# A change to a kernel

A Trainium2 kernel in raw Bass. Each change is traced through the code before it is run; then its result is given, and at the end why.

## The inputs

The reference program's inputs, by name, type and shape:

~~~text
L0_attn_x: float32 [8, 512, 128]
L0_attn_w_qkv: float32 [128, 3072]
L0_attn_w_out: float32 [1024, 128]
L0_attn_b_out: float32 [128]
L0_attn_ln_gamma: float32 [128]
L0_attn_ln_beta: float32 [128]
L0_ffn_gate_w: float32 [8, 128]
L0_ffn_w_up: float32 [8, 256, 128]
L0_ffn_w_down: float32 [8, 128, 256]
L0_ffn_expert_bias: float32 [8]
L1_attn_W_qkv: float32 [128, 3072]
L1_attn_b_qkv: float32 [3072]
L1_attn_W_out: float32 [1024, 128]
L1_attn_b_out: float32 [128]
L1_ffn_router_w: float32 [8, 128]
L1_ffn_wg: float32 [8, 128, 512]
L1_ffn_wu: float32 [8, 128, 512]
L1_ffn_wd: float32 [8, 512, 128]
~~~

## The kernel

This version passes the check below. Parts that the changes do not touch are left out, as marked.

~~~python
import numpy as np
import concourse.bass as bass
from concourse import mybir
from contextlib import ExitStack
P = 128
DIM = 128
BATCHES = 8
SEQ = 512
TILES_B = SEQ // P
TILES = BATCHES * TILES_B
INNER = 1024
GROUPS = INNER // P
N_GROUPS = BATCHES * GROUPS
EXPERTS = 8
TOP_K = 2
# ... lines 16 to 18 left out
CAP = int(1.25 * BATCHES * SEQ / EXPERTS)
SLOTS = EXPERTS * CAP
SLOT_TILES = CAP // P
SLOT_ROWS = SLOTS // P
# ... lines 23 to 29 left out
WIDTH = (32, 64)
WHEN = (
    dict(project=(-0.11, 0.67), maxima=(0.97, 1.82), rows=(1.85, 1.85), probs=(2.21, 3.17),
         last=(3.18, 3.24), mix=(3.51, 4.19), out=(4.24, 5.01), ahead=(-2.20, -0.56),
# ... lines 34 to 40 stand in the diff
C_IDENT = 0
C_BEFORE = C_IDENT + P
C_LOWER = C_BEFORE + P
C_SLOT0 = C_LOWER + EXPERTS * EXPERTS
C_SAME = C_SLOT0 + EXPERTS
C_COUNT = C_SAME + P
C_ROW = C_COUNT + P
C_WIDTH = C_ROW + 1
def constants():
    c = np.zeros((P, C_WIDTH), np.float32)
    c[:, C_IDENT:C_BEFORE] = np.eye(P)
    c[:, C_BEFORE:C_LOWER] = np.triu(np.ones((P, P)), 1)
    c[:, C_LOWER:C_SLOT0] = np.tril(np.ones((EXPERTS, EXPERTS)), -1).reshape(-1)
    c[:, C_SLOT0:C_SAME] = np.arange(EXPERTS) * CAP
    c[:, C_SAME:C_COUNT] = np.tile(np.eye(EXPERTS), (P // EXPERTS, P // EXPERTS))
    c[:, C_COUNT:C_ROW] = np.arange(P)
    c[:, C_ROW] = np.arange(P)
    return c
def program_order():
    order, streams = [], []
    def stream(part, at, calls, steps, start, end):
        streams.append((part, at, calls, steps, start, end))
    def flush():
        events = []
        for i, (part, at, calls, steps, start, end) in enumerate(streams):
# ... lines 66 to 69 left out
        events.sort(key=lambda e: e[:2])
        order.extend((part, *at) for _, _, part, at in events)
        streams.clear()
    def experts0(s, at, routed):
        stream("load0", (s,), 2, 2, at - 1, at + 0.9)
        for b in range(BATCHES):
            here = at + b * EXPERT_ROUNDS
# ... lines 77 to 80 left out
    def attention(l, at):
        heads = HEADS[l]
        stream("load_attention", (l,), 1, 1, at - GROUPS, at - GROUPS)
        def queue(part, numbers, calls, steps, n):
            start, end = WHEN[l][part]
            stream(part, numbers, calls, steps, at + n + start, at + n + end)
        for n in range(N_GROUPS):
# ... lines 88 to 94 left out
            if g == GROUPS - 1:
                queue("out", (l, b), 9, 12, n)
                if l == 0:
                    queue("finish", (b,), 1, 1, n)
# ... lines 99 to 107 stand in the diff
    experts0(0, 0, False)
    attention(0, at)
    experts0(1, at + N_GROUPS + OUT_OF_ATTENTION, True)
    flush()
    order.append(("experts1", 0))
    stream("fold", (), 1, 1, -GROUPS, -GROUPS)
# ... lines 114 to 122 stand in the diff
        self.places = list(places)
        self.busy = set()
        self.at, self.nth, self.number, self.former, self.current = {}, {}, {}, {}, {}
# ... lines 126 to 130 left out
        self.at[key] = place
# ... lines 132 to 134 left out
        self.current[place] = key
    def give(self, key):
        self.busy.remove(self.at[key])
class Engine:
    def __init__(self, queue):
        self.queue = queue
        self.seen = {}
    def wait_ge(self, semaphore, value):
        if self.seen.get(semaphore.name, 0) < value:
            self.queue.wait_ge(semaphore, value)
            self.seen[semaphore.name] = value
class Plan:
# ... lines 147 to 149 left out
        self.moments, self.xn, self.xt = Ring(range(3)), Ring(range(2)), Ring(range(3))
# ... lines 151 to 155 left out
        self.bank = {k: p for r in rings for k, p in r.at.items()}
        self.nth = {k: n for r in rings for k, n in r.nth.items()}
        self.fills, count = {}, dict.fromkeys(range(8), 0)
# ... lines 159 to 185 left out
    def route(self, s, b):
# ... lines 187 to 212 left out
    def rows(self, l, n):
# ... lines 214 to 228 left out
    def mix(self, l, n):
# ... lines 230 to 250 left out
        for _ in range(8):
# ... lines 252 to 254 left out
    def finish(self, b):
        self.moments.take(("y", b))
        yield
    def settle(self, b):
# ... lines 259 to 266 left out
    def experts1(self, s):
        self.once(self.other, ("weights", s))
        for bit in range(TOP_BIT, -1, -1):
# ... lines 270 to 274 left out
        def turn(e):
            for part in range(2):
                self.once(self.other, ("rows", s, e, part))
# ... lines 278 to 296 left out
def build(nc, x, w_qkv0, w_out0, b_out0, gamma0, beta0, gate0, up0, down0, bias0,
# ... lines 298 to 301 left out
    u32 = mybir.dt.uint32
# ... lines 303 to 305 left out
    AX = mybir.AxisListType
    T_, S_, V_, G_, Y_ = nc.tensor, nc.scalar, nc.vector, nc.gpsimd, nc.sync
    order = program_order()
    plan = Plan(order)
    bank, nth, fills = plan.bank, plan.nth, plan.fills
    with ExitStack() as ctx:
        def sb(name, shape, dt=fp32):
            return ctx.enter_context(nc.sbuf_tensor(name, shape, dt))
        def sem(name):
            return ctx.enter_context(nc.semaphore(name))
        def sems(name, n):
            return [sem(f"{name}{i}") for i in range(n)]
        X = sb("X", [P, TILES, DIM])
        cst = sb("cst", [P, C_WIDTH])
        ident = cst[:, C_IDENT:C_BEFORE]
        before = cst[:, C_BEFORE:C_LOWER]
        lower = cst[:, C_LOWER:C_SLOT0].rearrange("p (a e j) -> p a e j", a=1, e=EXPERTS)
        slot0 = cst[:, C_SLOT0:C_SAME].rearrange("p (a e) -> p a e", a=1)
        same_expert = cst[:, C_SAME:C_COUNT]
        count = cst[:, C_COUNT:C_ROW]
        row_number = cst[:, C_ROW:C_WIDTH]
        ones = sb("ones", [P, P])
        minus_half = sb("minus_half", [P, TILES_B])
        wqkv = sb("wqkv", [P, 3 * INNER])
        wout = sb("wout", [P, GROUPS, DIM])
        bqk = sb("bqk", [P, 2 * GROUPS])
        bv = sb("bv", [P, GROUPS])
        rows = sb("rows", [P, 4, DIM])
# ... lines 334 to 336 left out
        xn = [sb(f"xn{i}", [P, TILES_B, DIM]) for i in range(2)]
# ... lines 338 to 352 left out
        N_VALUES = 4
        values = [sb(f"values{i}", [P, TILES_B, P]) for i in range(N_VALUES)]
        N_PROB = 5
# ... lines 356 to 362 left out
        ARENA = 80 * 256
# ... lines 364 to 378 left out
        carve = Carve(ARENA - GROUPS * SEQ)
# ... lines 380 to 387 left out
        for at in (3 * TILE, IDLE * TILE):
            carve = Carve(at)
            hid0.append([carve(2, SEQ) for _ in range(3)])
        prob, total, inverse, weighted, mixed = [], [], [], [], []
        for heads in HEADS:
            carve = Carve()
            prob.append([carve(heads, SEQ) for _ in range(N_PROB)])
            total.append([carve(heads, SEQ) for _ in range(2)])
            inverse.append([carve(SEQ) for _ in range(2)])
            weighted.append([carve(SEQ) for _ in range(2)])
            mixed.append(carve(GROUPS, SEQ))
# ... lines 399 to 410 stand in the diff
        scan = [carve(2, TILES, EXPERTS) for _ in range(2)]
        tmp = [carve(TILES, EXPERTS) for _ in range(3)]
        weight_t = carve(TILES * EXPERTS)
        reach = carve(TILES * EXPERTS)
        thr, cand, bit_step = (carve(1) for _ in range(3))
# ... lines 416 to 427 stand in the diff
        assert carve.at <= KEEP
# ... lines 429 to 440 stand in the diff
        step_done = sem("step_done")
        constants_set = sem("constants_set")
        var_ready = sem("var_ready")
# ... lines 444 to 450 stand in the diff
        hot_used = sem("hot_used")
        high = sem("high")
        x_high, up_high = sem("x_high"), sem("up_high")
        squared = sem("squared")
        max_high = sem("max_high")
        spread = sem("spread")
        logits_exp = sem("logits_exp")
        rows_high = sem("rows_high")
        weights_high = sem("weights_high")
        normed = sem("normed")
        y_normed = sem("y_normed")
        inverted = sem("inverted")
        rstd_ready = sem("rstd_ready")
        summed = sem("summed")
        got_consts, got_small = sem("got_consts"), sem("got_small")
        got_x = sems("got_x", BATCHES)
        got_up, got_down, got_qkv = sem("got_up"), sem("got_down"), sem("got_qkv")
        stacked = sems("stacked", N_STACK)
# ... lines 469 to 476 stand in the diff
            return filled[bank[key]], fills[key]
        def read(key):
            return released[bank[key]], nth[key] + 1
# ... lines 480 to 494 left out
        for key, slot in plan.xn.at.items():
            if key[0] == "r":
                stores[key] = 16 * (sum(plan.xn.at[k] == slot for k in stores) + 1)
        def tokens_sent(key):
            return tokens_stored[plan.xn.at[key]], stores[key]
# ... lines 500 to 505 stand in the diff
            return OUT_EPS if key[0] == "y" else LN_EPS
        def standardised(key):
            return (y_normed, key[1] + 1) if key[0] == "y" else (normed, plan.xn.number[key] + 1)
# ... lines 509 to 540 left out
        def _(queue):
# ... lines 542 to 546 left out
            def three_products(out_ap, weights, moving):
                for i, (w, m) in enumerate(((0, 0), (0, 1), (1, 0))):
                    ins = T_.matmul(out_ap, weights[w], moving[m], start=i == 0, stop=i == 2)
                return ins
            def turn(out_ap, tiles):
                for t, tile in enumerate(tiles):
                    ins = T_.matmul(out_ap[:, t * P:(t + 1) * P], tile, ident, is_transpose=True)
                return ins
# ... lines 555 to 560 left out
            def logits(key, weights):
# ... lines 562 to 565 left out
                for t in range(TILES_B):
                    ins = T_.matmul(bk[:, t * EXPERTS:(t + 1) * EXPERTS], xT[i][:, t * P:(t + 1) * P], weights,
# ... lines 568 to 576 left out
            def route(s, b):
# ... lines 578 to 588 left out
            def compute0(s, b):
# ... lines 590 to 598 left out
                def down(e):
# ... lines 600 to 654 left out
            def weigh(l, n, kt):
# ... lines 656 to 661 left out
                for h in range(HEADS[l]):
                    c = slice(width * h, width * (h + 1))
                    ins = T_.matmul(bk[c, :], values[n % N_VALUES][:, kt, c],
# ... lines 665 to 684 left out
            def mix(l, n):
# ... lines 686 to 689 left out
                for h in range(HEADS[l]):
                    ins = T_.matmul(bk[width * h:width * (h + 1), :], ones[:, 0:width], total[l][i][:, h, :],
# ... lines 692 to 707 left out
            def project_out(l, b):
# ... lines 709 to 711 left out
                for t in range(TILES_B):
                    for g in range(GROUPS):
                        ins = T_.matmul(bk[:, t * P:(t + 1) * P], mixed[l][:, g, t * P:(t + 1) * P], wout[:, g, :],
# ... lines 715 to 719 left out
            def fold():
# ... lines 721 to 723 left out
                for g in range(GROUPS):
                    ins = T_.matmul(bk[:, 0:DIM], bv[:, g:g + 1].to_broadcast([P, P]), wout[:, g, :],
                                    start=g == 0, stop=g == GROUPS - 1)
                ins.then_inc(done, 1)
                yield
            def search(s):
                pe.wait_ge(routed, (s + 1) * BATCHES)
                bk, done = place(("weights", s))
                per_row = P // EXPERTS
                turn(bk, [W[:, i * per_row:(i + 1) * per_row, :].rearrange("p t e -> p (t e)")
                          for i in range(TILES // per_row)]).then_inc(done, 1)
# ... lines 735 to 740 left out
                T_.matmul(bk[:, 0:P], thr_wide, ident, is_transpose=True).then_inc(done, 1)
            def positions(s):
# ... lines 743 to 750 left out
                for j in range(n_all):
                    if j % step == 0:
                        pe.wait_ge(hot, (s * n_all + j) // step + 1)
                    ins = T_.matmul(bk[:, 0:2 * SLOT_ROWS], within_hot[j // step % 2][:, j % step, :],
                                    row_hot[:, j, :, :].rearrange("p x r -> p (x r)"), start=j == 0, stop=j == n_all - 1)
                    if j == n_all - 1:
                        ins.then_inc(done, 1)
                    elif j % step == step - 1:
                        ins.then_inc(hot_used, 1)
            def turn_gathered(s, e):
                i = e % 2
# ... lines 762 to 768 stand in the diff
                turn_gathered(s, 0)
                for e in range(EXPERTS):
                    i = e % 2
                    flat = halves[i].rearrange("p a b -> p (a b)")
                    h = hid1[i]
                    pe.wait_ge(*read(("rows", s, e, 1)))
# ... lines 775 to 786 left out
                    pe.wait_ge(*read(("wide", s, e, HID1 // P - 1, 1)))
                    pe.wait_ge(*experts_in(down_in, s, e, 16))
                    for part, (lo, hi) in enumerate(((0, 4), (4, SLOT_TILES))):
                        bk, done = place(("narrow", s, e, part))
                        for t in range(lo, hi):
                            for f in range(HID1 // P):
                                ins = T_.matmul(bk[:, (t - lo) * P:(t - lo + 1) * P], h[:, f, t * P:(t + 1) * P],
                                                wd[:, i, f, :], start=f == 0, stop=f == HID1 // P - 1)
                        ins.then_inc(done, 1)
# ... lines 796 to 800 left out
        def _(queue):
            act = Engine(queue)
            def fill_xt(key):
# ... lines 804 to 808 left out
                S_.activation(xT[i][:, :], psum[:, bank["norm", key], :], ACT.Copy).then_inc(
                    released[bank["norm", key]], 1)
            def standardise(key, to, sources, semaphore):
                i = plan.moments.at[key]
                act.wait_ge(rstd_ready, plan.moments.number[key] + 1)
                for t in range(TILES_B):
                    ins = S_.activation(to[:, t, :], sources[t], ACT.Identity, bias=shift[i][:, t:t + 1],
                                        scale=rstd[i][:, t:t + 1])
# ... lines 817 to 826 left out
            def settle(b):
# ... lines 828 to 862 left out
            def route(s, b):
# ... lines 864 to 925 left out
            def rows_of_maxima(l, n):
# ... lines 927 to 934 left out
            def probabilities(l, n):
                scale = float(WIDTH[l]) ** -0.5
                for kt in range(TILES_B):
# ... lines 938 to 944 left out
                    for h in range(HEADS[l]):
                        key = ("prob", l, n, kt, h)
                        act.wait_ge(*written(key))
                        S_.activation(prob[l][tile % N_PROB][:, h, :], psum[:, bank[key], :], ACT.Exp,
                                      scale=scale).then_inc(released[bank[key]], 1)
# ... lines 950 to 962 left out
            def mix(l, n):
# ... lines 964 to 976 left out
                S_.activation(r.rearrange("p (t h w) -> p t h w", t=TILES_B, h=HEADS[l]),
                              recips[n % 2][:, :, :].unsqueeze(3).to_broadcast([P, TILES_B, HEADS[l], WIDTH[l]]),
                              ACT.Copy).then_inc(spread, 1)
                yield
            def experts1(s):
                def turn_gathered(e):
# ... lines 983 to 988 left out
                    for part, (lo, hi) in enumerate(((0, 4), (4, SLOT_TILES))):
                        key = ("rows", s, e, part)
                        act.wait_ge(*written(key))
                        S_.activation(flat[:, lo * P:hi * P], psum[:, bank[key], 0:(hi - lo) * P],
                                      ACT.Copy).then_inc(rows_high, 1)
                def split_weights(e):
                    i = e % 2
                    act.wait_ge(*experts_in(gate_up_in, s, e, 32))
# ... lines 997 to 1000 left out
                    for j, w in enumerate((wg, wu)):
                        S_.activation(stack[i][:, 0, 2 * j, :], w[:, i, :], ACT.Copy).then_inc(weights_high, 1)
                split_weights(0)
                turn_gathered(0)
                for e in range(EXPERTS):
                    i = e % 2
                    for f in range(HID1 // P):
                        for half in range(2):
                            at = (e * HID1 // P + f) * 2 + half
                            key = ("gate", s, e, f, half)
                            if at >= 3:
                                old = divmod(at - 3, 2 * HID1 // P)
                                act.wait_ge(*read(("wide", s, old[0], *divmod(old[1], 2))))
# ... lines 1014 to 1016 left out
                            S_.activation(gated[at % 3], psum[:, bank[key], 0:HALF_CAP], ACT.Silu).then_inc(
                                released[bank[key]], 1)
                            if f == 0 and half == 0 and e + 1 < EXPERTS:
                                split_weights(e + 1)
# ... lines 1021 to 1032 stand in the diff
                             settle=settle, experts1=experts1))
        @block.vector
        def _(queue):
            dve = Engine(queue)
            counts = {}
            def tick(ins, semaphore=step_done):
                ins.then_inc(semaphore, 1)
                counts[semaphore.name] = counts.get(semaphore.name, 0) + 1
                return semaphore, counts[semaphore.name]
            def give(ins, key):
                ins.then_inc(released[bank[key]], 1)
                return read(key)
            x_done = [(got_x[b], 16) for b in range(BATCHES)]
            latest = {}
            def moments(key, sources):
# ... lines 1048 to 1050 left out
                st = [tick(V_.bn_stats(stats[i][:, t, :], sources[t])) for t in range(TILES_B)]
                for t in range(TILES_B):
                    dve.wait_ge(*st[t])
# ... lines 1054 to 1059 stand in the diff
                yield
            def ranks(value, rank):
                wide = [P, TILES_B, EXPERTS, EXPERTS]
                vj = value.unsqueeze(2).to_broadcast(wide)
# ... lines 1064 to 1069 left out
                dve.wait_ge(got_consts, 16)
# ... lines 1071 to 1077 left out
            def load0(s):
                yield
                for j, c in enumerate(range(0, UP0, SEQ)):
                    cols = slice(c, c + SEQ)
                    dve.wait_ge(up_high, s * UP0 // SEQ + j + 1)
# ... lines 1083 to 1086 left out
            def prepare0(s, b):
# ... lines 1088 to 1090 left out
                dve.wait_ge(x_high, s * BATCHES + b + 1)
# ... lines 1092 to 1097 left out
                dve.wait_ge(*read(("logit", key)))
# ... lines 1099 to 1109 left out
            def compute0(s, b):
# ... lines 1111 to 1122 left out
                def down(e):
# ... lines 1124 to 1127 left out
                    for t in range(TILES_B):
                        tile = b * TILES_B + t
                        ins = V_.scalar_tensor_tensor(
# ... lines 1131 to 1221 left out
            def project_out(l, b):
# ... lines 1223 to 1240 left out
            def finish(b):
# ... lines 1242 to 1244 left out
            def settle(b):
# ... lines 1246 to 1262 left out
            def route(s, b):
                key, here = ("r", s, b), slice(b * TILES_B, (b + 1) * TILES_B)
# ... lines 1265 to 1271 left out
                if "route" in latest:
                    dve.wait_ge(*latest["route"])
# ... lines 1274 to 1279 left out
                dve.wait_ge(logits_exp, s * BATCHES + b + 1)
# ... lines 1281 to 1286 left out
                if s == 0:
                    dve.wait_ge(*read(("out", 0, BATCHES - 1)))
# ... lines 1289 to 1295 left out
                a = tick(V_.tensor_scalar(r_sel[:, :], r_sel[:, :], TOPW_EPS, None, ALU.add))
                dve.wait_ge(*a)
                a = tick(V_.reciprocal(r_inv[:, :], r_sel[:, :]))
                dve.wait_ge(*a)
# ... lines 1300 to 1315 stand in the diff
                key = ("weights", s)
                dve.wait_ge(*region_free(s))
                dve.wait_ge(*written(key))
                c = give(V_.tensor_copy(weight_t, psum[:, bank[key], 0:TILES * EXPERTS]), key)
                dve.wait_ge(got_consts, 16)
# ... lines 1321 to 1340 left out
            def positions(s):
# ... lines 1342 to 1379 left out
                m0, m1, m2 = tmp
# ... lines 1381 to 1390 left out
                for k in range(TOP_K):
# ... lines 1392 to 1394 left out
                    dve.wait_ge(*a)
                    a = tick(V_.tensor_reduce(kept_k[:, k, :], m1, AX.X, ALU.add))
                    dve.wait_ge(*a)
# ... lines 1398 to 1413 stand in the diff
                a = tick(V_.tensor_tensor(slot_row, slot_k, within, ALU.subtract))
                dve.wait_ge(*a)
                a = tick(V_.tensor_scalar(kept_k, kept_k, -float(OUTSIDE), float(OUTSIDE), ALU.mult, ALU.add))
# ... lines 1417 to 1423 left out
                a = tick(V_.tensor_tensor(hot_rows, count[:, 0:SLOT_ROWS].unsqueeze(1).to_broadcast(shape),
                                          slot_row.rearrange("p k t -> p (k t)").unsqueeze(2).to_broadcast(shape),
                                          ALU.is_equal))
                dve.wait_ge(*a)
# ... lines 1428 to 1434 stand in the diff
                within_flat = within.rearrange("p k t -> p (k t)")
                for j in range(0, n_all, step):
                    part = [P, step, P]
                    dve.wait_ge(*a)
                    if j >= 2 * step:
                        dve.wait_ge(hot_used, s * (n_all // step - 1) + j // step - 1)
                    tick(V_.tensor_tensor(within_hot[j // step % 2], count.unsqueeze(1).to_broadcast(part),
# ... lines 1442 to 1456 stand in the diff
                        give(V_.tensor_tensor(flat[:, CAP + lo * P:CAP + hi * P], psum[:, bank[key], 0:(hi - lo) * P],
                                              flat[:, lo * P:hi * P].bitcast(fp32), ALU.subtract), key)
                def split_weights(e):
# ... lines 1460 to 1468 left out
                for e in range(EXPERTS):
                    if e >= 2:
                        dve.wait_ge(*written(("narrow", s, e - 2, 1)))
                    for f in range(HID1 // P):
                        for half in range(2):
                            at = (e * HID1 // P + f) * 2 + half
                            key = ("wide", s, e, f, half)
                            dve.wait_ge(*read(("gate", s, e, f, half)))
# ... lines 1477 to 1482 left out
                        turn_gathered(e + 1)
                yield
# ... lines 1485 to 1491 stand in the diff
            pool = Engine(queue)
            def invert_deviation(key):
# ... lines 1494 to 1496 left out
                G_.tensor_scalar(rstd[i][:, :], mv[i][:, :, 1], eps_of(key), None, ALU.add).then_inc(inverted, 1)
                pool.wait_ge(inverted, 3 * at + 1)
                G_.tensor_tensor(rstd[i][:, :], rstd[i][:, :], minus_half[:, :], ALU.pow).then_inc(inverted, 1)
                pool.wait_ge(inverted, 3 * at + 2)
                G_.tensor_tensor(shift[i][:, :], mv[i][:, :, 0], rstd[i][:, :], ALU.mult).then_inc(inverted, 1)
                pool.wait_ge(inverted, 3 * at + 3)
                G_.tensor_scalar(shift[i][:, :], shift[i][:, :], -1.0, None, ALU.mult).then_inc(rstd_ready, 1)
# ... lines 1504 to 1508 left out
            def probabilities(l, n):
                heads = HEADS[l]
                to = total[l][n % 2]
                for kt in range(TILES_B):
# ... lines 1513 to 1515 left out
                    if kt:
                        old = prob[l][(tile - 1) % N_PROB] if kt == 1 else to
                        pool.wait_ge(*read(("prob", l, n, kt, heads - 1)))
# ... lines 1519 to 1524 left out
                        for h in range(heads):
                            ins = G_.tensor_tensor(to[:, h, :], old[:, h, :], prob[l][tile % N_PROB][:, h, :], ALU.add)
                        ins.then_inc(summed, 1)
                        yield
# ... lines 1529 to 1566 stand in the diff
            def load(to, of, semaphore):
                Y_.dma_start(to, of).then_inc(semaphore, 16)
            def load0(s):
                if s:
                    sp.wait_ge(*last_value(0, BATCHES - 1))
                    for slot in (IDLE, IDLE + 1):
                        for event in idle_tile(slot):
                            sp.wait_ge(*event)
# ... lines 1575 to 1579 left out
            def load_attention(l):
                if l:
                    sp.wait_ge(*written(("narrow", 0, EXPERTS - 1, 1)))
                    sp.wait_ge(*written(("out", 0, BATCHES - 1)))
# ... lines 1584 to 1586 left out
            def project(l, n):
# ... lines 1588 to 1590 left out
                if stack_free(l, n):
                    sp.wait_ge(*stack_free(l, n))
                for w in "qk":
                    sp.wait_ge(*read((w, l, n)))
# ... lines 1595 to 1601 left out
            def rows_of_maxima(l, n):
                s, i, st = n % N_STACK, n % 2, stack[n % N_STACK]
                at, slot = PARTS[l][-1][1], PARTS[l][-1][3]
                sp.wait_ge(*read(("top", l, n)))
# ... lines 1606 to 1610 left out
            def route(s, b):
                key = ("r", s, b)
                i = plan.xn.at[key]
                yield
                sp.wait_ge(normed, plan.xn.number[key] + 1)
# ... lines 1616 to 1622 stand in the diff
                    i = e % 2
                    load(wg[:, i, :], wg1[:, e, :], gate_up_in[i])
                    load(wu[:, i, :], wu1[:, e, :], gate_up_in[i])
                def load_down(e):
                    load(wd[:, e % 2, :, :], wd1[:, e, :, :], down_in[e % 2])
                if s:
                    sp.wait_ge(*last_value(1, BATCHES - 1))
                else:
                    sp.wait_ge(*written(("down", 1, BATCHES - 1, EXPERTS - 1)))
# ... lines 1632 to 1634 left out
                for e in range(EXPERTS):
                    if e == 0:
                        sp.wait_ge(weights_low, s * EXPERTS * 2 + 2)
                        load_gate_up(2)
# ... lines 1639 to 1653 stand in the diff
            load(gate_b[:, :], bias0.partition_broadcast(P), got_small)
            load(gate_w[:, :], gate0, got_small)
            load(router_w[:, :], router1, got_small)
            load(bqk[:, :], b_qk1, got_small)
            load(bv[:, :], b_v1, got_small)
            for b in range(1, BATCHES):
# ... lines 1660 to 1673 stand in the diff
    a = {
        "x": f["L0_attn_x"],
        "w_qkv0": f["L0_attn_w_qkv"],
# ... lines 1677 to 1695 left out
def kernel(**inputs):
# ... lines 1697 to 1700 left out
    for name, a in lay_out(inputs).items():
        arrays[f"in_{name}"] = a
        args[name] = nc.dram_tensor(f"in_{name}", a.shape, mybir.dt.from_np(a.dtype),
                                    kind="ExternalInput").ap()
# ... lines 1705 to 1707 left out
~~~

## The check

Each version is built for the chip and then run in the instruction-level simulator with its race detector on. The run must end, and the outputs must be finite and agree with the reference within bounds. A version can fail by a data race, a semaphore race, a deadlock, NaN or inf, wrong values, a read of memory that it has not written, or a refusal by the build. The simulator fills memory that was never written with NaN and refuses most reads of bytes that still belong to an earlier tile.

## Change 1, to the kernel above

~~~diff
--- before.py
+++ after.py
@@ -34,7 +34,7 @@
          finish=(4.85, 4.85), settle=(5.19, 5.40)),
     dict(project=(0.12, 0.60), maxima=(1.02, 1.56), rows=(1.78, 1.78), probs=(2.21, 3.17),
          last=(3.03, 3.30), mix=(3.53, 4.18), out=(4.15, 4.75), ahead=(-2.50, -0.89),
-         gather=(-5.50, -4.00), collect=(-4.00, -2.60), route=(4.90, 6.70)))
+         route=(4.90, 6.70)))
 EXPERT_ROUNDS = 1.6
 INTO_ATTENTION = 1.2
 OUT_OF_ATTENTION = 2.7
@@ -99,9 +99,6 @@
                     queue("settle", (b,), 2, 2, n)
             if g == 0:
                 queue("ahead", (l, b), 3, 3, n)
-                if l == 1:
-                    queue("gather", (0, b), TILES_B * TOP_K, TILES_B * TOP_K, n)
-                    queue("collect", (0, b), TILES_B * TOP_K, TILES_B * TOP_K, n)
             if g == GROUPS - 1 and l == 1:
                 queue("route", (1, b), 6, 6, n)
     at = EXPERT_ROUNDS * BATCHES - INTO_ATTENTION
@@ -114,9 +111,6 @@
     attention(1, 0)
     flush()
     order.append(("experts1", 1))
-    for b in range(BATCHES):
-        order.extend([("gather", 1, b)] * (TILES_B * TOP_K))
-        order.extend([("collect", 1, b)] * (TILES_B * TOP_K))
     return order
 class Ring:
     def __init__(self, places):
@@ -399,12 +393,9 @@
         COPIES = (((0, 0, QH, KH), (32, 0, QL, KH), (64, 0, QH, KL)),
                   ((0, 0, QH, KH), (64, 0, QL, KH), (0, 2, QH, KL)))
         PARTS = (((96, 96, 98, 0),), ((P, P, P, 0), (64, 65, 67, 2)))
-        N_GOT = 8
-        KEEP = ARENA - (2 * TILES * EXPERTS + 2 * TOP_K * TILES + N_GOT * DIM)
+        KEEP = ARENA - 2 * TILES * EXPERTS
         carve = Carve(KEEP)
         W, R = carve(TILES, EXPERTS), carve(TILES, EXPERTS)
-        idx_in, w_k = carve(TOP_K, TILES), carve(TOP_K, TILES)
-        got = [carve(DIM) for _ in range(N_GOT)]
         carve = Carve()
         kept = carve(TILES, EXPERTS)
         flags = carve(2, TILES, EXPERTS)
@@ -416,12 +407,13 @@
         cnt = carve(1).bitcast(bf16)[:, 0:1]
         same_bf16 = carve(P // 2).bitcast(bf16)
         thr_wide = carve(P)
-        slot_k, kept_k = carve(2, TILES), carve(2, TILES)
+        slot_k, kept_k, idx = carve(2, TILES), carve(2, TILES), carve(2, TILES)
         within, slot_row = carve(2, TILES), carve(2, TILES)
         row_hot = carve(2 * TILES, SLOT_ROWS).bitcast(bf16).rearrange("p j (x r) -> p j x r", x=2)
         within_hot = [carve(16, P // 2).bitcast(bf16) for _ in range(2)]
-        token_of = carve(SLOT_ROWS)
-        rows_in = [carve(SLOT_TILES, DIM) for _ in range(2)]
+        token_of, empty = carve(SLOT_ROWS), carve(SLOT_ROWS)
+        rows_in = [carve(SLOT_TILES, DIM + EXPERTS) for _ in range(2)]
+        slot_weight = carve(EXPERTS, SLOT_TILES)
         gated = [carve(HALF_CAP) for _ in range(3)]
         hid1 = [carve(HID1 // P, CAP) for _ in range(2)]
         rows_out = [carve(SLOT_TILES, DIM) for _ in range(2)]
@@ -429,12 +421,11 @@
         wg, wu, wd = (wqkv[:, i * 2 * HID1:(i + 1) * 2 * HID1].rearrange("p (e f) -> p e f", e=2) for i in range(3))
         wd = wd.rearrange("p e (f d) -> p e f d", d=DIM)
         psum = ctx.enter_context(nc.psum_tensor("psum", [P, 8, 512], fp32))
-        tokens = nc.dram_tensor("tokens", (TILES * P, DIM), fp32, kind="Internal").ap()
-        slots_out = nc.dram_tensor("slots_out", (SLOTS, DIM), fp32, kind="Internal").ap()
+        tokens = nc.dram_tensor("tokens", ((TILES + 1) * P, DIM + EXPERTS), fp32, kind="Internal").ap()
+        sums = nc.dram_tensor("sums", ((TILES + 1) * P, DIM), fp32, kind="Internal").ap()
         tokens_v = tokens.rearrange("(t p) d -> p t d", p=P)
-        slots_v = slots_out.rearrange("(e s p) d -> e p s d", e=EXPERTS, p=P)
+        sums_v = sums.rearrange("(t p) d -> p t d", p=P)
         x_v = x.rearrange("b (t p) d -> b p t d", p=P)
-        out_v = out.rearrange("b (t p) d -> b p t d", p=P)
         filled = sems("filled", 8)
         released = sems("released", 8)
         weighed = sem("weighed")
@@ -444,7 +435,7 @@
         x_low, up_low = sem("x_low"), sem("up_low")
         ones_set = sem("ones_set")
         weights_low = sem("weights_low")
-        collected = sem("collected")
+        slot_weights = sem("slot_weights")
         searching = sem("searching")
         hot = sem("hot")
         routed = sem("routed")
@@ -469,8 +460,9 @@
         max_rows = sems("max_rows", N_STACK)
         tokens_stored = sems("tokens_stored", 2)
         gate_up_in, down_in = sems("gate_up_in", 2), sems("down_in", 2)
-        rows_ready, slots_stored = sems("rows_ready", 2), sems("slots_stored", 2)
-        gathered = sems("gathered", N_GOT)
+        rows_ready = sems("rows_ready", 2)
+        no_token, weights_stored, sums_stored = sem("no_token"), sem("weights_stored"), sem("sums_stored")
+        scattered = sem("scattered")
         stored = sem("stored")
         N_SMALL = 9
         def written(key):
@@ -500,6 +492,10 @@
         def all_tokens_sent(s):
             return [max((tokens_sent(k) for k in stores if k[1] <= s and plan.xn.at[k] == slot), key=lambda e: e[1])
                     for slot in range(2) if any(plan.xn.at[k] == slot and k[1] <= s for k in stores)]
+        def all_scattered(s, e):
+            return scattered, 16 * SLOT_TILES * (s * EXPERTS + e + 1)
+        def x_settled(s, b):
+            return read(("out", 1, b)) if s else read(("down", 1, b, EXPERTS - 1))
         def experts_in(sems_, s, e, each):
             return sems_[e % 2], each * (s * EXPERTS // 2 + e // 2 + 1)
         def eps_of(key):
@@ -762,7 +758,7 @@
                 pe.wait_ge(*experts_in(rows_ready, s, e, 16 * SLOT_TILES))
                 for part, (lo, hi) in enumerate(((0, 4), (4, SLOT_TILES))):
                     bk, done = place(("rows", s, e, part))
-                    turn(bk, [rows_in[i][:, t, :] for t in range(lo, hi)]).then_inc(done, 1)
+                    turn(bk, [rows_in[i][:, t, 0:DIM] for t in range(lo, hi)]).then_inc(done, 1)
             def experts1(s):
                 search(s)
                 positions(s)
@@ -1021,12 +1017,15 @@
                     if e + 1 < EXPERTS:
                         turn_gathered(e + 1)
                     if e >= 2:
-                        act.wait_ge(*experts_in(slots_stored, s, e - 2, 16))
+                        act.wait_ge(*all_scattered(s, e - 2))
+                    act.wait_ge(slot_weights, s * EXPERTS + e + 1)
                     for part, (lo, hi) in enumerate(((0, 4), (4, SLOT_TILES))):
                         key = ("narrow", s, e, part)
                         act.wait_ge(*written(key))
-                        S_.activation(rows_out[i][:, lo:hi, :], psum[:, bank[key], 0:(hi - lo) * P].rearrange(
-                            "p (t d) -> p t d", d=DIM), ACT.Copy).then_inc(released[bank[key]], 1)
+                        for t in range(lo, hi):
+                            ins = S_.activation(rows_out[i][:, t, :], psum[:, bank[key], (t - lo) * P:(t - lo + 1) * P],
+                                                ACT.Identity, scale=slot_weight[:, e, t:t + 1])
+                        ins.then_inc(released[bank[key]], 1)
                 yield
             play(order, dict(load0=load0, prepare0=prepare0, route=route, ahead=ahead, compute0=compute0,
                              project=project, rows=rows_of_maxima, probs=probabilities, last=last_tile, mix=mix,
@@ -1054,6 +1053,8 @@
                     ins = V_.bn_aggr(mv[i][:, t, :], stats[i][:, t, :])
                     tick(ins, var_ready if t == TILES_B - 1 else step_done)
             def normalise(key, b):
+                if key[:2] == ("a", 1):
+                    x_done[b] = got_x[b], 32
                 dve.wait_ge(*x_done[b])
                 moments(key, [X[:, b * TILES_B + t, :] for t in range(TILES_B)])
                 yield
@@ -1300,16 +1301,6 @@
                 latest["route"] = tick(V_.tensor_tensor(W[:, here, :], value, r_inv[:, :].unsqueeze(2).to_broadcast(wide),
                                                         ALU.mult), routed)
                 yield
-            def collect(s, b):
-                for t in range(b * TILES_B, (b + 1) * TILES_B):
-                    for k in range(TOP_K):
-                        at = t * TOP_K + k
-                        dve.wait_ge(gathered[at % N_GOT], 16 * ((s * TILES * TOP_K + at) // N_GOT + 1))
-                        dve.wait_ge(*x_done[b])
-                        x_done[b] = tick(V_.scalar_tensor_tensor(out=X[:, t, :], in0=got[at % N_GOT],
-                                                                 scalar=w_k[:, k, t:t + 1], in1=X[:, t, :],
-                                                                 op0=ALU.mult, op1=ALU.add), collected)
-                        yield
             def bits(v):
                 return v.bitcast(i32)
             def search(s):
@@ -1398,16 +1389,10 @@
                     a = tick(V_.tensor_tensor(m2, m1, m0, ALU.mult))
                     dve.wait_ge(*a)
                     a = tick(V_.tensor_reduce(slot_k[:, k, :], m2, AX.X, ALU.add))
-                    dve.wait_ge(*a)
-                    a = tick(V_.tensor_tensor(m2, m1, W, ALU.mult))
-                    dve.wait_ge(*a)
-                    a = tick(V_.tensor_reduce(w_k[:, k, :], m2, AX.X, ALU.add))
-                dve.wait_ge(*a)
-                a = tick(V_.tensor_scalar(w_k, w_k, 0.5, None, ALU.mult))
-                dve.wait_ge(*a)
-                a = tick(V_.tensor_copy(bits(idx_in), slot_k))
-                dve.wait_ge(*a)
-                a = tick(V_.tensor_scalar(bits(within), bits(idx_in), P - 1, None, ALU.bitwise_and))
+                dve.wait_ge(*a)
+                a = tick(V_.tensor_copy(bits(idx), slot_k))
+                dve.wait_ge(*a)
+                a = tick(V_.tensor_scalar(bits(within), bits(idx), P - 1, None, ALU.bitwise_and))
                 dve.wait_ge(*a)
                 a = tick(V_.tensor_copy(within, bits(within)))
                 dve.wait_ge(*a)
@@ -1428,7 +1413,7 @@
                 for k in range(TOP_K):
                     part = slice(k * TILES, (k + 1) * TILES)
                     c = tick(V_.tensor_tensor(tile_part[:, part, :], hot_rows[:, part, :],
-                                              count[:, 0:TILES].unsqueeze(2).to_broadcast([P, TILES, SLOT_ROWS]),
+                                              count[:, 1:TILES + 1].unsqueeze(2).to_broadcast([P, TILES, SLOT_ROWS]),
                                               ALU.mult))
                 dve.wait_ge(*c)
                 a = tick(V_.tensor_scalar(row_part, hot_rows, row_number, None, ALU.mult))
@@ -1442,15 +1427,22 @@
                                           within_flat[:, j:j + step].unsqueeze(2).to_broadcast(part), ALU.is_equal), hot)
                 key = ("tokens", s)
                 dve.wait_ge(*written(key))
-                a = tick(V_.tensor_copy(token_of, psum[:, bank[key], 0:SLOT_ROWS]))
+                tile_of = psum[:, bank[key], SLOT_ROWS:2 * SLOT_ROWS]
+                a = tick(V_.scalar_tensor_tensor(out=empty, in0=tile_of, scalar=0.5, in1=row_number.to_broadcast(
+                    [P, SLOT_ROWS]), op0=ALU.is_lt, op1=ALU.mult))
+                dve.wait_ge(*a)
+                a = tick(V_.tensor_tensor(token_of, psum[:, bank[key], 0:SLOT_ROWS], empty, ALU.add))
                 dve.wait_ge(*a)
                 give(V_.scalar_tensor_tensor(
-                    out=bits(token_of), in0=psum[:, bank[key], SLOT_ROWS:2 * SLOT_ROWS], scalar=float(P), in1=token_of,
+                    out=bits(token_of), in0=tile_of, scalar=float(P), in1=token_of,
                     op0=ALU.mult, op1=ALU.add), key)
             def experts1(s):
                 def turn_gathered(e):
                     i = e % 2
                     flat = halves[i].rearrange("p a b -> p (a b)")
+                    dve.wait_ge(*experts_in(rows_ready, s, e, 16 * SLOT_TILES))
+                    tick(V_.tensor_scalar(slot_weight[:, e, :], rows_in[i][:, :, DIM + e], 0.5, None, ALU.mult),
+                         slot_weights)
                     for part, (lo, hi) in enumerate(((0, 4), (4, SLOT_TILES))):
                         key = ("rows", s, e, part)
                         dve.wait_ge(rows_high, (s * EXPERTS + e) * 2 + part + 1)
@@ -1485,7 +1477,7 @@
             tick(V_.memset(ones[:, :], 1.0), constants_set)
             tick(V_.memset(minus_half[:, :], -0.5), constants_set)
             play(order, dict(load0=load0, prepare0=prepare0, compute0=compute0, project=project, maxima=maxima,
-                             rows=rows_of_maxima, mix=mix, out=project_out, finish=finish, settle=settle, route=route, collect=collect,
+                             rows=rows_of_maxima, mix=mix, out=project_out, finish=finish, settle=settle, route=route,
                              ahead=lambda l, b: normalise(("a", l, b), b), fold=fold, experts1=experts1))
         @block.gpsimd
         def _(queue):
@@ -1529,38 +1521,43 @@
             def finish(b):
                 invert_deviation(("y", b))
                 yield
-            def gather(s, b):
-                for i in range(2):
-                    pool.wait_ge(*experts_in(slots_stored, s, EXPERTS - 2 + i, 16))
-                for t in range(b * TILES_B, (b + 1) * TILES_B):
-                    for k in range(TOP_K):
-                        at = s * TILES * TOP_K + t * TOP_K + k
-                        if at >= N_GOT:
-                            pool.wait_ge(collected, at - N_GOT + 1)
-                        G_.indirect_dma_start(
-                            got[at % N_GOT], None, slots_out,
-                            bass.IndirectOffsetOnAxis(ap=idx_in[:, k, t:t + 1].bitcast(u32), axis=0),
-                            bounds_check=SLOTS - 1, oob_is_err=False).then_inc(gathered[at % N_GOT], 16)
-                        yield
             def experts1(s):
                 def gather_rows(e):
                     i = e % 2
                     pool.wait_ge(*read(("tokens", s)))
                     for event in all_tokens_sent(s):
                         pool.wait_ge(*event)
+                    pool.wait_ge(no_token, 48)
+                    pool.wait_ge(weights_stored, 16 * BATCHES * (s + 1))
                     if e >= 2:
                         pool.wait_ge(*written(("rows", s, e - 2, 1)))
+                        pool.wait_ge(slot_weights, s * EXPERTS + e - 1)
                     for t in range(SLOT_TILES):
                         r = e * SLOT_TILES + t
                         G_.indirect_dma_start(
                             rows_in[i][:, t, :], None, tokens,
                             bass.IndirectOffsetOnAxis(ap=token_of[:, r:r + 1].bitcast(u32), axis=0),
-                            bounds_check=TILES * P - 1, oob_is_err=False).then_inc(rows_ready[i], 16)
+                            bounds_check=(TILES + 1) * P - 1, oob_is_err=False).then_inc(rows_ready[i], 16)
+                def scatter_rows(e):
+                    pool.wait_ge(sums_stored, 16 * BATCHES * (s + 1))
+                    if s or e:
+                        pool.wait_ge(*(all_scattered(s, e - 1) if e else all_scattered(0, EXPERTS - 1)))
+                    for t in range(SLOT_TILES):
+                        r = e * SLOT_TILES + t
+                        pool.wait_ge(*read(("narrow", s, e, t // 4)))
+                        G_.indirect_dma_start(
+                            sums, bass.IndirectOffsetOnAxis(ap=token_of[:, r:r + 1].bitcast(u32), axis=0),
+                            rows_out[e % 2][:, t, :], None, bounds_check=(TILES + 1) * P - 1, oob_is_err=True,
+                            compute_op=ALU.add).then_inc(scattered, 16)
+                gather_rows(0)
+                gather_rows(1)
                 for e in range(EXPERTS):
-                    gather_rows(e)
+                    if e + 2 < EXPERTS:
+                        gather_rows(e + 2)
+                    scatter_rows(e)
                 yield
             play(order, dict(prepare0=of_batch("f"), route=of_batch("r"), ahead=of_batch("a"), probs=probabilities,
-                             finish=finish, gather=gather, experts1=experts1))
+                             finish=finish, experts1=experts1))
         @block.sync
         def _(queue):
             sp = Engine(queue)
@@ -1616,7 +1613,16 @@
                 if s:
                     for j in range(2):
                         sp.wait_ge(*experts_in(rows_ready, 0, EXPERTS - 2 + j, 16 * SLOT_TILES))
-                Y_.dma_start(tokens_v[:, b * TILES_B:(b + 1) * TILES_B, :], xn[i][:, :, :]).then_inc(tokens_stored[i], 16)
+                here = slice(1 + b * TILES_B, 1 + (b + 1) * TILES_B)
+                Y_.dma_start(tokens_v[:, here, 0:DIM], xn[i][:, :, :]).then_inc(tokens_stored[i], 16)
+                yield
+                sp.wait_ge(*x_settled(s, b))
+                Y_.dma_start(sums_v[:, here, :], X[:, b * TILES_B:(b + 1) * TILES_B, :]).then_inc(sums_stored, 16)
+                yield
+                yield
+                yield
+                sp.wait_ge(routed, s * BATCHES + b + 1)
+                Y_.dma_start(tokens_v[:, here, DIM:], W[:, b * TILES_B:(b + 1) * TILES_B, :]).then_inc(weights_stored, 16)
                 yield
             def experts1(s):
                 def load_gate_up(e):
@@ -1639,15 +1645,23 @@
                     if 0 < e + 1 < EXPERTS and e + 3 < EXPERTS:
                         sp.wait_ge(weights_low, (s * EXPERTS + e + 1) * 2 + 2)
                         load_gate_up(e + 3)
-                    if s and e < 2:
-                        sp.wait_ge(collected, TILES * TOP_K)
-                    sp.wait_ge(*read(("narrow", s, e, 0)))
-                    sp.wait_ge(*read(("narrow", s, e, 1)))
-                    Y_.dma_start(slots_v[e], rows_out[e % 2]).then_inc(slots_stored[e % 2], 16)
                     if e + 2 < EXPERTS:
+                        sp.wait_ge(*written(("narrow", s, e, 1)))
                         load_down(e + 2)
+                sp.wait_ge(*all_scattered(s, EXPERTS - 1))
+                if s:
+                    Y_.dma_start(out.rearrange("b (q r) d -> (b q) (r d)", r=BATCHES * SEQ // P),
+                                 sums[P:, :].rearrange("(p r) d -> p (r d)", p=P)).then_inc(stored, 16)
+                else:
+                    for b in range(BATCHES):
+                        load(X[:, b * TILES_B:(b + 1) * TILES_B, :],
+                             sums_v[:, 1 + b * TILES_B:1 + (b + 1) * TILES_B, :], got_x[b])
                 yield
             load(cst[:, :], consts, got_consts)
+            sp.wait_ge(got_consts, 16)
+            load(tokens[0:P, 0:DIM], ident, no_token)
+            load(tokens[0:P, DIM:], cst[:, C_SLOT0:C_SAME], no_token)
+            load(sums[0:P, :], ident, no_token)
             load(X[:, 0:TILES_B, :], x_v[0], got_x[0])
             for r, v in enumerate((b_out0, gamma0, beta0, b_out1)):
                 load(rows[:, r, :], v.partition_broadcast(P), got_small)
@@ -1660,14 +1674,10 @@
                 load(X[:, b * TILES_B:(b + 1) * TILES_B, :], x_v[b], got_x[b])
             play(order, dict(load0=load0, load_attention=load_attention, project=project, rows=rows_of_maxima,
                              route=route, experts1=experts1))
-            for b in range(BATCHES):
-                sp.wait_ge(collected, TILES * TOP_K + (b + 1) * TILES_B * TOP_K)
-                Y_.dma_start(out_v[b], X[:, b * TILES_B:(b + 1) * TILES_B, :]).then_inc(stored, 16)
-            sp.wait_ge(stored, 16 * BATCHES)
-            for i in range(2):
-                sp.wait_ge(*experts_in(slots_stored, 1, EXPERTS - 2 + i, 16))
+            sp.wait_ge(stored, 16)
             for event in all_tokens_sent(1):
                 sp.wait_ge(*event)
+            sp.wait_ge(weights_stored, 32 * BATCHES)
 def lay_out(inputs):
     f = {k: np.asarray(v) for k, v in inputs.items()}
     w1, b1 = f["L1_attn_W_qkv"], f["L1_attn_b_qkv"]
~~~

### Trace

1. The diff, in order.
- `WHEN` and `program_order`: the gather and collect streams go.
- `KEEP` becomes `ARENA - 2 * TILES * EXPERTS`; `idx_in`, `w_k`, `got` go.
- Carve: `idx`, `empty`, `slot_weight` added; `rows_in` rows become 136 wide.
- DRAM: `tokens` is 4224 x 136, `sums` is 4224 x 128, `slots_out` goes.
- Semaphores: `slot_weights`, `no_token`, `weights_stored`, `sums_stored`, `scattered` come; `collected`, `slots_stored`, `gathered` go.
- Helpers `all_scattered`, `x_settled`.
- PE turns columns `0:DIM`. ACT scales its output by `slot_weight`.
- DVE: `x_done` becomes 32 for ("a", 1, b); `collect` goes; `positions` computes tile numbers 1 to 32 and `empty`; `turn_gathered` writes `slot_weight`.
- Pool: gathers run two ahead, then accumulating scatters.
- SP: three stores per route, X reloaded from `sums`, one output DMA.

2. Space. Growth is idx 64 + empty 40 + rows_in 2*5*8 = 80 + slot_weight 40 = 224 words, with slot_k and kept_k unchanged. `KEEP` rises by 2*2*32 + 8*128 = 1152 words. The assertion held before, so it holds with more room. W and R keep their 512 words at the top.

3. Token numbers. `count[:, 1:TILES + 1]` gives 1 to 32. A filled slot gets tile*128 + row, at most 4096 + 127 = 4223, equal to the bound `(TILES + 1) * P - 1`. An empty slot has tile 0, so `is_lt` 0.5 gives 1 times `row_number`, hence row p. Each DVE instruction has one PSUM input; the other is SBUF. `give` sits on the last of the three PSUM reads, after waits on the earlier ones.

4. Are rows 0 to 127 written first? SP stores `ident` and `C_SLOT0` columns into `tokens`, and `ident` into `sums`, after `got_consts` 16. That makes 48 on `no_token`, and Pool waits for 48. The dummy weights e*640 are finite, and their products land in `sums[0:P]`, outside `sums[P:, :]`. Every byte of a gathered row has a writer.

5. SP's route has six resumptions: initial yield, tokens, sums, two bare yields, weights. For s=1 the stream makes 6 calls, matching. Calls for s=0 are in left-out lines 77 to 80. W's `routed` tick precedes the last yield of DVE's route, so the sixth SP call waits on work placed no later, as far as the printed lines show.

6. Weights. W holds batch b after `routed` reaches s*8+b+1, and SP waits for that before the store. Pool waits `weights_stored` 128*(s+1), which is all eight. Can a pass-1 token store overwrite rows still being gathered in pass 0? SP's route with s=1 waits both `rows_ready` semaphores at 80*4, covering all eight gathers. The W store follows on the same queue.
W itself is rewritten in pass 1. Its pass-0 DMAs ended before gather, scatter, X reload and `got_x` 32, on which DVE's normalise waits.

7. `rows_in`. Gather 2 waits `written(("rows", s, 0, 1))` and `slot_weights` 8s+1, so both PE and DVE have finished slot 0. Gather 7 waits 8s+6, expert 5's tick. The widened row is 136 words on both sides. DVE itself waits 80*(4s + e//2 + 1) before reading. The next five increments on that semaphore come only after those readers, so no foreign increment can meet the wait.

8. `slot_weight` on ACT: it waits `slot_weights` 8s+e+1, then `Identity` with a [P,1] scale, which is a legal pointer operand. Columns `DIM + e` hold W for expert e; times 0.5 equals the former `w_k` factor. The output scale is thus preserved, applied before the sum.
`rows_out[i]` is rewritten after `all_scattered(s, e - 2)`. For e=2 that is 80*(8s+1).

9. Deadlock? Pool order is g0, g1, g2, s0, g3, s1 and so on to g7, s5, s6, s7. g2 needs PE's turn of 0 and DVE's weights for 0; neither needs a scatter. s0 needs ACT's narrow 0. ACT at e=2 needs s0, issued before g3. DVE's turn of e+1 needs g(e+1), which sits behind s(e-2), which needs narrow e-2 read by ACT; ACT does that in its iteration e-2. No cycle appears. SP's `load_down(e + 2)` now waits PE's narrow write, which is the last reader of that `wd` slot.

10. `sums` ordering. Scatter waits `sums_stored` 128*(s+1). For s=0 `x_settled` is read of ("down", 1, b, 7), for s=1 read of ("out", 1, b); both releases are DVE's. Whether each is on the last X write is in left-out lines. Between experts Pool waits the full 80 per expert, so a token picked by two experts is added serially. This matters: the Trainium skill on DMA says an accumulate reads its destination and writes later, and another write between is lost.

11. Inside one expert, five scatters (t = 0..4) go out with only `read(("narrow", s, e, t // 4))` between them. Can two name the same row? An expert takes a token once, so filled slots are distinct. Within one DMA, empty slots are distinct by p. Two tiles of one expert share row p only if both are empty there, which takes fewer than 512 kept tokens. The mean demand is 4096*2/8 = 1024 against CAP 640, so experts are likely full, though a skewed gate could leave one short. A lost addend there touches only unused rows. Whether the race detector compares the named rows or the whole `sums` tensor is not settled by the printed lines. This is the one access left without an ordering line.

12. X reload. SP waits 640 on `scattered`, then loads `sums_v[:, 1 + b * TILES_B ...]` into X. The stores reading X finished before any scatter; ACT's reads preceded `normed`, which SP waited for. DVE then waits `got_x[b]` 32, and earlier waits of 16 were met long before. The pass-1 store to `sums` for b follows out(1, b), which needed that reload, so the reload's read of those rows has ended.

13. DVE `positions`, removed waits. In k=0 the final reduce reads m2; k=1 writes m2 only after two printed waits on later ticks. After the loop `dve.wait_ge(*a)` precedes the copy into `bits(idx)`, and each following step waits.

14. Output: r = 32, (b q) = 8*16 = 128 rows of 4096 words; `sums[P:, :]` gives 128 x 4096 in the same token order. SP waits all pass-1 scatters first. The closing waits include `stored` 16 and `weights_stored` 256 = 16 transfers of 16; the counts fit.

15. Weighing. Lifetimes, counts and shapes all close. The riskiest new access is the accumulating scatter into `sums`: `all_scattered(s, e - 1)` closes it between experts, while inside an expert only distinct token numbers do. Should that be judged a conflict, a data race would be the first failure. The more likely forecast is a pass.

Verdict before the run: it passes the check (chance of passing: 64 in 100).

### Result

The version failed with a data race.

~~~text
RaceCondition: Single-core race (core 0)
READ(sums) without proper synchronization with prior op WRITE(sums) that updates scattered to 784, but this READ only waited on scattered >= 720. Both are SDMA packets (numbered per (queue, engine) ring, over the whole run, in the order their producers registered them): prior is packet #108 on SWDGE queue 0 (qPoolDynamic) engine 8; current is packet #109 on SWDGE queue 0 (qPoolDynamic) engine 8: same ring (engine 8), but no packet from #108 up to (not including) #109 carries DMB, and a bit on the later packet itself orders nothing before it. Remedy: DMB on the earlier packet (or one between th [cut]
Prior Instruction I-36126 :  PL DMACopy out=[dt.float32@sums_set:[[128, 4224], [1, 128]]] in=[dt.float32@arena_set+16780:[[20480, 128], [1, 128]], dt.uint32@arena_set+8204:[[20480, 128], [1, 1]], R[Pool_val_4223_36124]] queue=qPoolDynamic mode=Copy oob_is_err=True cce_op=AluOpType.add single_packet=False ant_dge_precooked=False  update:S[scattered]+=16
Current Instruction I-36130 :  PL DMACopy out=[dt.float32@sums_set:[[128, 4224], [1, 128]]] in=[dt.float32@arena_set+16908:[[20480, 128], [1, 128]], dt.uint32@arena_set+8205:[[20480, 128], [1, 1]], R[Pool_val_4223_36128]] queue=qPoolDynamic mode=Copy oob_is_err=True cce_op=AluOpType.add single_packet=False ant_dge_precooked=False  update:S[scattered]+=16
~~~

## Why change 1 failed

Another version passed the same check. Against the failing version (the hunks that bear on the fault; 7 others are left out):

~~~diff
--- before.py
+++ after.py
@@ -55,6 +56,7 @@
     c[:, C_SAME:C_COUNT] = np.tile(np.eye(EXPERTS), (P // EXPERTS, P // EXPERTS))
     c[:, C_COUNT:C_ROW] = np.arange(P)
     c[:, C_ROW] = np.arange(P)
+    c[:, C_EMPTY:] = np.arange(P)[:, None] + P * (np.arange(SLOT_ROWS) % SLOT_TILES)
     return c
 def program_order():
     order, streams = [], []
@@ -317,7 +319,8 @@
         slot0 = cst[:, C_SLOT0:C_SAME].rearrange("p (a e) -> p a e", a=1)
         same_expert = cst[:, C_SAME:C_COUNT]
         count = cst[:, C_COUNT:C_ROW]
-        row_number = cst[:, C_ROW:C_WIDTH]
+        row_number = cst[:, C_ROW:C_EMPTY]
+        empty_row = cst[:, C_EMPTY:C_WIDTH]
         ones = sb("ones", [P, P])
         minus_half = sb("minus_half", [P, TILES_B])
         wqkv = sb("wqkv", [P, 3 * INNER])
@@ -421,8 +424,8 @@
         wg, wu, wd = (wqkv[:, i * 2 * HID1:(i + 1) * 2 * HID1].rearrange("p (e f) -> p e f", e=2) for i in range(3))
         wd = wd.rearrange("p e (f d) -> p e f d", d=DIM)
         psum = ctx.enter_context(nc.psum_tensor("psum", [P, 8, 512], fp32))
-        tokens = nc.dram_tensor("tokens", ((TILES + 1) * P, DIM + EXPERTS), fp32, kind="Internal").ap()
-        sums = nc.dram_tensor("sums", ((TILES + 1) * P, DIM), fp32, kind="Internal").ap()
+        tokens = nc.dram_tensor("tokens", ((SLOT_TILES + TILES) * P, DIM + EXPERTS), fp32, kind="Internal").ap()
+        sums = nc.dram_tensor("sums", ((SLOT_TILES + TILES) * P, DIM), fp32, kind="Internal").ap()
         tokens_v = tokens.rearrange("(t p) d -> p t d", p=P)
         sums_v = sums.rearrange("(t p) d -> p t d", p=P)
         x_v = x.rearrange("b (t p) d -> b p t d", p=P)
@@ -1428,8 +1431,8 @@
                 key = ("tokens", s)
                 dve.wait_ge(*written(key))
                 tile_of = psum[:, bank[key], SLOT_ROWS:2 * SLOT_ROWS]
-                a = tick(V_.scalar_tensor_tensor(out=empty, in0=tile_of, scalar=0.5, in1=row_number.to_broadcast(
-                    [P, SLOT_ROWS]), op0=ALU.is_lt, op1=ALU.mult))
+                a = tick(V_.scalar_tensor_tensor(out=empty, in0=tile_of, scalar=0.5, in1=empty_row,
+                                                 op0=ALU.is_lt, op1=ALU.mult))
                 dve.wait_ge(*a)
                 a = tick(V_.tensor_tensor(token_of, psum[:, bank[key], 0:SLOT_ROWS], empty, ALU.add))
                 dve.wait_ge(*a)
~~~

The message names two scatters. 720 = 16 * 5 * 9 is `all_scattered(1, 0)`, and 784 = 16 * 49, so I-36126 is tile t = 3 and I-36130 is tile t = 4 of s = 1, e = 1. The index columns 8204 and 8205 differ by one, as r = 8 and r = 9 do. Between them stands only `pool.wait_ge(*read(("narrow", s, e, t // 4)))`, which covers ACT's output and not the earlier DMA.

Both accumulate into `sums`. In every tile an empty slot p gets row p, from `in1=row_number.to_broadcast(` with tile number 0. If slot p is empty in both tiles, both DMAs read and rewrite row p. The message names no row, but filled slots of one expert hold distinct tokens, and the version below, which changes the rows given to empty slots, passes.

The rule comes from the Trainium skill's DMA page: an accumulate reads its destination and writes it later, and sharing a queue does not make a later DMA's read wait for an earlier DMA's write. The message says the same of one ring without a barrier.

The repair sets `P * (np.arange(SLOT_ROWS) % SLOT_TILES)`, so the five tiles own separate spare rows; `in1=empty_row` uses them, and both DRAM tensors grow. The overlap is gone, which is a cure.

Only the checker objects. A lost addend would land in rows 0 to 127 of `sums`, which neither `sums[P:, :]` nor the X reload reads.

The trace in hindsight. Step 11 reached the exact pair and stopped short. It set down that tiles of one expert share row p when both are empty there, with fewer than 512 tokens kept, and then leaned on "experts are likely full" from a mean of 1024 against a CAP of 640. A mean does not bound one expert in either pass, and no printed line makes an expert full; the spare rows exist because slots can stay empty.

It also excused the overlap because lost data is unused, yet the check fails on any unordered read or write of DRAM bytes that an earlier DMA writes, used or not. Step 15 then wrote that "inside an expert only distinct token numbers do" close the access, against step 3, which had given every empty slot of every tile row p.

Step 10 had already stated the read-then-write rule and applied it between experts only. Applying it to `for t in range(SLOT_TILES)`, where no `scattered` wait stands, would have shown the race.

The space sum and the semaphore counts elsewhere recount correctly.

To carry over. Where a change adds several accumulating indirect DMAs with no completion wait between them, check that their indices are disjoint across the DMAs as well as within each, including the padding index given to empty slots. Do not let the harmlessness of the padding rows close a race under a checker that reports any unordered overlap with a write.
